# A change to a kernel

A Trainium2 kernel in raw Bass. Each change is traced through the code before it is run; then its result is given, and at the end why.

## The inputs

From the reference program:

~~~python
kernel_name = 'mk_dlrm_tower_d1_rec_r8_2c91ea'
~~~

The reference program's inputs, by name, type and shape:

~~~text
dense_ctx: float32 [1024, 16]
ids: int32 [1024, 32]
tbl_0: float32 [1250, 16]
tbl_1: float32 [125000, 16]
tbl_2: float32 [1000, 16]
tbl_3: float32 [125000, 16]
tbl_4: float32 [1000, 16]
tbl_5: float32 [12500, 16]
tbl_6: float32 [1250, 16]
tbl_7: float32 [1000, 16]
tbl_8: float32 [1000, 16]
tbl_9: float32 [125000, 16]
tbl_10: float32 [1000, 16]
tbl_11: float32 [1000, 16]
tbl_12: float32 [1250, 16]
tbl_13: float32 [125000, 16]
tbl_14: float32 [1000, 16]
tbl_15: float32 [12500, 16]
tbl_16: float32 [125000, 16]
tbl_17: float32 [1000, 16]
tbl_18: float32 [1250, 16]
tbl_19: float32 [125000, 16]
tbl_20: float32 [12500, 16]
tbl_21: float32 [1000, 16]
tbl_22: float32 [1250, 16]
tbl_23: float32 [12500, 16]
tbl_24: float32 [12500, 16]
tbl_25: float32 [125000, 16]
tbl_26: float32 [1000, 16]
tbl_27: float32 [1000, 16]
tbl_28: float32 [1000, 16]
tbl_29: float32 [1250, 16]
tbl_30: float32 [12500, 16]
tbl_31: float32 [12500, 16]
W_top1: float32 [208, 512]
b_top1: float32 [512]
W_top2: float32 [512, 256]
b_top2: float32 [256]
W_top3: float32 [256, 1]
L0_rec_W0: float32 [32, 32, 64]
L0_rec_W1: float32 [32, 64, 64]
L0_rec_W2: float32 [32, 64, 64]
~~~

## The kernel

This version passes the check below. Parts that the changes do not touch are left out, as marked.

~~~python
import concourse.bass as bass
from concourse import mybir
# ... lines 3 to 8 stand in the diff
    return 8 * "ABCD".index(COPIES[copy // 8]) + copy % 8
def cin_tower_kernel(nc, dense_t, ids, table, first_row, w_top1, b_top1, w_top2, b_top2, w_top3,
                     w0_in, w0_swapped_in, w1_in, w2_in, y_out):
    fp32, i32 = mybir.dt.float32, mybir.dt.int32
    ALU, ACT = mybir.AluOpType, mybir.ActivationFunctionType
    P = 128
    _, PERIODS, GATHERS = ids.shape
    FIELDS = len(first_row)
    EMB = table.shape[1]
    HID = w1_in.shape[2]
    CTX, BATCH = dense_t.shape
    TOP1, TOP2 = w_top1.shape[1], w_top2.shape[1]
    BT = BATCH // PERIODS
# ... lines 22 to 27 stand in the diff
    TILES = FIELDS // QUAD
    STEPS = 2 * TILES
    UNITS = 2
    QUADS = TILES // UNITS
    SUBS = 2 * PERIODS
    L0 = len(LAYER0_TILES)
    RING0 = 5
    GROUPS = [(0, 4), (4, 4)]
    FIRST = [(0, 2), (2, 2), (4, 1), (5, 3)]
    BUFFERS = 3
    LISTS = 3
    RING = 5
# ... lines 40 to 99 stand in the diff
        if value > 0:
            eng.wait_ge(sem, value)
    with ExitStack() as ctx:
        def sb(name, shape, dt=fp32):
            return ctx.enter_context(nc.sbuf_tensor(name, shape, dt))
        def ps(name, shape):
            return ctx.enter_context(nc.psum_tensor(name, shape, fp32))
        def sem(name):
            return ctx.enter_context(nc.semaphore(name))
        w0 = sb("w0", [P, L0, HID])
        w1 = sb("w1", [P, STEPS, HID])
        w2 = sb("w2", [P, STEPS, HID])
        t1a = sb("t1a", [P, TOP1])
        t1b = sb("t1b", [HID + CTX, TOP1])
        t2 = sb("t2", [P, TOP1 // P, TOP2])
        t3 = sb("t3", [P, TOP2 // P])
        b1 = sb("b1", [P, TOP1 // P])
        b2 = sb("b2", [P, TOP2 // P])
        ident = sb("ident", [P, P])
        idx = sb("idx", [P, PERIODS, GATHERS], i32)
        emb = [sb(f"emb{n}", [P, GATHERS * EMB]) for n in range(EMBS)]
        rows = sb("rows", [P, BUFFERS * TILES, N])
# ... lines 122 to 128 stand in the diff
        za = sb("za", [P, BATCH])
        zb_yv = sb("zb_yv", [P, BATCH])
        zb, yv = zb_yv[0:HID + CTX, :], zb_yv[YV:YV + 1, :]
        h1 = sb("h1", [P, TOP1 // P, 4 * BT])
        h2 = sb("h2", [P, TOP2 // P, 4 * BT])
        w0_swapped = h1[:, :, :].rearrange("p m b -> p (m b)")[:, 0:L0 * HID].rearrange("p (t k) -> p t k", k=HID)
        x1 = [ps(f"x1{n}", [P, HALF]) for n in "ab"]
        x2 = [ps(f"x2{n}", [P, HALF]) for n in "ab"]
        acc = [ps(f"acc{n}", [P, HALF]) for n in "ab"]
        acc0 = ps("acc0", [P, HALF])
# ... lines 139 to 149 stand in the diff
        s_first = [sem(f"s_first{t}") for t in range(len(FIRST))]
        s_prod0v, s_prod0p = sem("s_prod0v"), sem("s_prod0p")
        s_prod, s_used = sem("s_prod"), sem("s_used")
        s_l0 = sem("s_l0")
        s_x1 = [sem(f"s_x1{n}") for n in "ab"]
        s_x2 = [sem(f"s_x2{n}") for n in "ab"]
        s_z1, s_z2, s_z3 = sem("s_z1"), sem("s_z2"), sem("s_z3")
        s_half12, s_half3 = sem("s_half12"), sem("s_half3")
        s_za, s_zb = sem("s_za"), sem("s_zb")
        s_tower, s_act, s_y = sem("s_tower"), sem("s_act"), sem("s_y")
        def tower_cols(g):
# ... lines 161 to 179 stand in the diff
                    to = bass.AP(field_dram.tensor, (q % LISTS * LENGTH + first * 8) * N,
                                 [[HALF, 2 * count], [step * 8 * N, times], [1, HALF]])
# ... lines 182 to 191 stand in the diff
                part = bass.AP(field_dram.tensor, (q % LISTS * LENGTH + t) * N, [[N, P], [1, count * N]])
                to = slot(q, t)
                sp.dma_start(rows[:, to:to + count, :], part).then_inc(done, 16)
            def rows_in(q, g):
                t, count = GROUPS[g]
                if q >= BUFFERS:
                    sp.wait_ge(s_prod, made(2, 2 * (q - BUFFERS) + 1, 1, g))
                wait_for(sp, s_rows[g], (q - 1) * 16)
                spread_rows(q, t, count, s_rows[g])
            sp.dma_start(idx[:, :, :], ids).then_inc(s_idx, 16)
            sp.dma_start(w0[:, :, :], w0_in).then_inc(s_w0, 16)
            sp.dma_start(w0_swapped, w0_swapped_in).then_inc(s_w0, 16)
            for w, w_in in ((w1, w1_in), (w2, w2_in)):
                sp.dma_start(w[:, :, :], w_in).then_inc(s_w12, 16)
            sp.dma_start(t1a[:, :], w_top1[0:P, :]).then_inc(s_top, 16)
            sp.dma_start(t1b[:, :], w_top1[P:, :]).then_inc(s_top, 16)
            sp.dma_start(t2[:, :, :], w_top2.rearrange("(t p) n -> p t n", p=P)).then_inc(s_top, 16)
            sp.dma_start(t3[:, :], w_top3.rearrange("(t p) o -> p (t o)", p=P),
                         allow_slow_non_contiguous=True).then_inc(s_top, 16)
            sp.dma_start(b1[:, :], b_top1.rearrange("(t p) -> p t", p=P),
                         allow_slow_non_contiguous=True).then_inc(s_top, 16)
# ... lines 213 to 222 stand in the diff
                for g in range(len(GROUPS)):
                    rows_in(q, g)
            for g in range(len(TOWER)):
                sp.wait_ge(s_act, stages_before(g + 1))
                sp.dma_start(y_out[tower_cols(g), :].rearrange("b o -> o b"), yv[:, tower_cols(g)]).then_inc(s_y, 16)
            sp.wait_ge(s_y, len(TOWER) * 16)
        @block.gpsimd
        def _(pool):
            nc.gpsimd.memset(ident[:, :], 0.0).then_inc(s_ident0, 1)
# ... lines 232 to 265 stand in the diff
                if p >= 1:
# ... lines 267 to 326 stand in the diff
            def sum12(p):
                dve.wait_ge(s_half12, p + 1)
                sum_d(za[:, p * BT:(p + 1) * BT], zin12[p % 2], DH, s_za)
            def sum3(p):
                if p < LAST:
                    dve.wait_ge(s_half3, p + 1)
# ... lines 333 to 383 stand in the diff
                        mm = nc.tensor.matmul(acc[j % 2][side * HID:(side + 1) * HID, :],
                                              (w1 if layer == 1 else w2)[:, step, :],
# ... lines 386 to 404 stand in the diff
                first, count = TOWER[g]
                width = count * BT
                cols = tower_cols(g)
                parts = TOP1 // P // top1_stages(g)
                wait_for(pe, s_act, stages_before(g) + stage)
                pe.wait_ge(s_field, fields)
                if stage < top1_stages(g):
                    m = [slice((parts * stage + j) * P, (parts * stage + j + 1) * P) for j in range(parts)]
                    pe.wait_ge(s_za, first + count)
                    if last_group(g):
                        pe.wait_ge(s_z2, SUBS)
                        pe.wait_ge(s_z3, SUBS - 2)
                        for j in range(parts):
                            nc.tensor.matmul(top1_sums(g, j), t1a[:, m[j]], za[:, cols], start=True, stop=False)
                    pe.wait_ge(s_zb, first + count)
                    for j in range(parts):
                        if not last_group(g):
                            nc.tensor.matmul(top1_sums(g, j), t1a[:, m[j]], za[:, cols], start=True, stop=False)
                        mm = nc.tensor.matmul(top1_sums(g, j), t1b[:, m[j]], zb[:, cols], start=False, stop=True)
                elif stage == top1_stages(g):
                    for j in range(TOP2 // P):
                        for k in range(TOP1 // P):
                            mm = nc.tensor.matmul(tower[:, j * width:(j + 1) * width], t2[:, k, j * P:(j + 1) * P],
                                                  h1[:, k, 0:width], start=(k == 0), stop=(k == TOP1 // P - 1))
                else:
                    for k in range(TOP2 // P):
                        mm = nc.tensor.matmul(tower[0:1, 0:width], t3[:, k:k + 1], h2[:, k, 0:width],
# ... lines 432 to 455 stand in the diff
                        towers += 1
                    if (j, i) in FIELDS_AT:
                        turn_fields(FIELDS_AT[j, i], towers)
                        turned += 1
                    for k, q in SUM0.get((j, i), []):
                        layer0(k, q)
            for stage in range(stages(len(TOWER) - 1)):
# ... lines 463 to 530 stand in the diff
                act.wait_ge(s_tower, stages_before(g) + stage + 1)
                if stage < top1_stages(g):
                    for j in range(parts):
                        m = parts * stage + j
                        done = nc.scalar.activation(h1[:, m, 0:width], top1_sums(g, j), ACT.Relu,
                                                    bias=b1[:, m:m + 1])
                elif stage == top1_stages(g):
                    for j in range(TOP2 // P):
                        done = nc.scalar.activation(h2[:, j, 0:width], tower[:, j * width:(j + 1) * width], ACT.Relu,
                                                    bias=b2[:, j:j + 1])
# ... lines 541 to 580 stand in the diff
            z3(SUBS - 2)
            z3(SUBS - 1)
            for stage in range(stages(len(TOWER) - 1)):
                tower_step(len(TOWER) - 1, stage)
def kernel(**inputs):
    import numpy as np
    import concourse.bacc as bacc
    from concourse.bass_utils import run_bass_kernel_spmd
    nc = bacc.Bacc("TRN2", target_bir_lowering=False, num_devices=1)
    given = dict(inputs)
    given["dense_t"] = np.asarray(given.pop("dense_ctx")).T
    fields = np.asarray(given["ids"]).shape[1]
# ... lines 593 to 599 stand in the diff
    for name in ("L0_rec_W1", "L0_rec_W2"):
        given[name] = np.asarray(given[name])[np.tile(m, 2), h]
    w0 = np.asarray(given.pop("L0_rec_W0"))
    given["w0"], given["w0_swapped"] = np.zeros((2, 128, len(LAYER0_TILES), w0.shape[2]), w0.dtype)
    seen = set()
    for k, tile in enumerate(LAYER0_TILES):
        for q in range(128):
            a, b = field_of(q + MATES), m[q, tile]
            if (a, b) not in seen:
                given["w0"][q, k] = w0[a, b]
# ... lines 610 to 624 left out
~~~

## The check

Each version is built for the chip and then run in the instruction-level simulator with its race detector on. The run must end, and the outputs must be finite and agree with the reference within bounds. A version can fail by a data race, a semaphore race, a deadlock, NaN or inf, wrong values, a read of memory that it has not written, or a refusal by the build. The simulator fills memory that was never written with NaN and refuses most reads of bytes that still belong to an earlier tile.

## Change 1, to the kernel above

~~~diff
--- before.py
+++ after.py
@@ -3,6 +3,7 @@
 from contextlib import ExitStack
 COPIES = "CCCCDABDABDABDABCDABCDABCDABCD"
 LIST_PARTS = ((0, 16, 0, 5, 3, 4), (0, 16, 1, 16, 4, 4), (0, 16, 0, 18, 4, 3), (0, 8, 1, 0, 1, 4), (8, 8, 1, 4, 3, 4))
+HALF_PARTS = ((0, 5, 3, 4), (1, 6, 3, 4), (2, 0, 1, 4), (3, 4, 3, 4), (2, 16, 4, 4), (3, 17, 4, 4), (0, 18, 4, 3), (1, 19, 4, 3))
 LAYER0_TILES = (0, 1, 2, 3, 4)
 MATES = 104
 def field_of(copy):
@@ -22,6 +23,8 @@
     HALF = 512
     PART = HALF // 2
     N = 2 * HALF
+    BH = BT // 2
+    FOUR = GATHERS // 2
     DH = EMB // 2
     QUAD = P // FIELDS
     EMBS = 2
@@ -40,60 +43,65 @@
     YV = 96
     LENGTH = 8 * len(COPIES)
     LAST = PERIODS - 1
+    END = SUBS
     def streams(j):
-        if j == 0:
-            return [(1, 0), (1, 1)]
-        if j == SUBS - 1:
-            return [(2, j - 1), (2, j)]
-        return [(1, j + 1), (2, j - 1)]
+        if j < 4:
+            return ([(1, 0)], [(2, 0), (1, 1)], [(2, 1)], [(1, 2), (1, 3)])[j]
+        if j == END:
+            return [(2, j - 2), (2, j - 1)]
+        return [(1, j), (2, j - 2)]
     def slot_of(layer, s):
-        return max(s - 1, 0) if layer == 1 else min(s + 1, SUBS - 1)
+        if layer == 1:
+            return 3 if s == 2 else s
+        return s + 1 if s < 2 else min(s + 2, END)
+    def alone(j):
+        return j in (0, 2, END)
     def vector_units(j):
-        a, b = streams(j)
-        if 1 <= j < SUBS - 1:
-            a, b = b, a
-        if j == 1:
-            return [(*stream, half, u) for half in range(2) for stream in (a, b) for u in range(UNITS)]
-        if j == SUBS - 1:
-            return [(*stream, half, u) for stream in (a, b) for half in range(2) for u in range(UNITS)]
-        return [(*stream, half, u) for half in range(2) for u in range(UNITS) for stream in (a, b)]
-    MADE = [unit for j in range(SUBS) for unit in vector_units(j)]
+        parts = streams(j)
+        if 5 <= j < END:
+            parts = parts[::-1]
+        if j in (1, 4):
+            return [(*stream, half, u) for half in range(2) for stream in parts for u in range(UNITS)]
+        if j == END:
+            return [(*stream, half, u) for stream in parts for half in range(2) for u in range(UNITS)]
+        return [(*stream, half, u) for half in range(2) for u in range(UNITS) for stream in parts]
+    MADE = [unit for j in range(END + 1) for unit in vector_units(j)]
     def made(layer, s, half, u):
         return MADE.index((layer, s, half, u)) + 1
     def pairs_of(j, half, u):
         return 2 * UNITS * j + UNITS * half + u + 1
     def taken(layer, s, half, u):
         j = slot_of(layer, s)
-        return pairs_of(j, half, u) if j < SUBS - 1 else made(layer, s, half, u) - pairs_of(j, 0, 0) + 1
-    FIELDS_AT = {(0, 3): 2}
+        if j < END:
+            return pairs_of(j, half, u)
+        return pairs_of(j, 0, 0) + vector_units(j).index((layer, s, half, u))
+    FIELDS_AT = {(1, 3): 2}
     SUM0 = {}
     for q in range(3, PERIODS):
-        FIELDS_AT[2 * q - 5, 3] = q
+        FIELDS_AT[2 * q - 3, 3] = q
     for q in range(2, PERIODS):
-        SUM0[2 * q - 2, 1] = [(k, q) for k in range(L0)]
-    def stretches(q):
-        if q < 2:
-            return [(0, GATHERS, 0)]
-        if q == 2:
-            return [(0, 9, 0), (9, 4, pairs_of(0, 0, 0)), (13, 3, pairs_of(0, 0, 1))]
-        if q == 3:
-            return [(0, 5, pairs_of(0, 1, 0)), (5, 5, pairs_of(0, 1, 1)), (10, 6, 0)]
-        return [(0, 5, 0), (5, 5, pairs_of(2 * q - 6, 0, 1)), (10, 6, 0)]
+        SUM0[2 * q - 1, 0] = [(k, q) for k in range(3)]
+        SUM0[2 * q - 1, 1] = [(k, q) for k in range(3, L0)]
+    LATE = 3
     TOWER = [(0, 4), (4, 4), (8, 4), (12, 2), (14, 2)]
-    TOWER_AT = {(11, 1): (0, 0), (13, 1): (0, 1), (15, 1): (0, 2), (17, 1): (0, 3),
-                (19, 1): (1, 0), (21, 1): (1, 1), (23, 1): (1, 2), (25, 1): (1, 3),
-                (27, 1): (2, 0), (29, 0): (2, 1), (29, 2): (2, 2), (30, 0): (2, 3),
-                (30, 1): (3, 0), (31, 1): (3, 1), (31, 3): (3, 2)}
+    TOWER_AT = {(12, 1): (0, 0), (14, 1): (0, 1), (16, 1): (0, 2), (18, 1): (0, 3),
+                (20, 1): (1, 0), (22, 1): (1, 1), (24, 1): (1, 2), (26, 1): (1, 3),
+                (28, 1): (2, 0), (30, 0): (2, 1), (30, 2): (2, 2), (31, 0): (2, 3),
+                (31, 1): (3, 0), (32, 1): (3, 1), (32, 3): (3, 2)}
     def top1_stages(g):
         return 2 if TOWER[g][1] == 4 else 1
     def stages(g):
         return top1_stages(g) + 2
     def stages_before(g):
         return sum(stages(a) for a in range(g))
-    def on_vector(q):
-        return q < 2
-    def made_before(q, k, vector):
-        return sum(on_vector(a) == vector for a in range(q + 1) for b in range(L0) if (a, b) < (q, k))
+    def turns(q):
+        return q + 2
+    def sums0(q):
+        return (q + 1) * L0
+    def list_parts(q):
+        return 2 * len(HALF_PARTS) + (q - 1) * len(LIST_PARTS)
+    def products_ahead(q):
+        return 2 * L0 if q == 1 else (q - 2) * L0
     def slot(q, t):
         return q % BUFFERS * TILES + t
     def wait_for(eng, sem, value):
@@ -122,7 +130,7 @@
         mates = sb("mates", [P, N])
         prod0 = sb("prod0", [P, RING0, N])
         prod = sb("prod", [P, RING, QUADS, HALF])
-        base = prod0[:, 0, 0:GATHERS].bitcast(i32)
+        base = prod0[:, 0, 0:2 * GATHERS].bitcast(i32).rearrange("q (n j) -> q n j", n=2)
         zin12 = [sb(f"zin12{n}", [P, N]) for n in range(2)]
         zin3_field = sb("zin3_field", [HID + FIELDS, N])
         zin3, field = zin3_field[0:HID, :], zin3_field[HID:HID + FIELDS, :]
@@ -139,11 +147,13 @@
         spread = ps("spread", [P, HALF])
         tower = spread
         field_dram = nc.dram_tensor("field_dram", [LISTS, LENGTH, N], fp32, kind="Internal").ap()
+        half_dram = nc.dram_tensor("half_dram", [2, LENGTH, HALF], fp32, kind="Internal").ap()
         s_w0, s_w0sum, s_w12 = sem("s_w0"), sem("s_w0sum"), sem("s_w12")
         s_top, s_ctx = sem("s_top"), sem("s_ctx")
         s_idx, s_base, s_at = sem("s_idx"), sem("s_base"), sem("s_at")
         s_ident0, s_ident = sem("s_ident0"), sem("s_ident")
         s_gather = [sem(f"s_gather{n}") for n in range(EMBS)]
+        s_gather_half = [sem(f"s_gather_half{n}") for n in range(2)]
         s_turned, s_field, s_listed = sem("s_turned"), sem("s_field"), sem("s_listed")
         s_mates = sem("s_mates")
         s_rows = [sem(f"s_rows{g}") for g in range(len(GROUPS))]
@@ -161,19 +171,38 @@
             first, count = TOWER[g]
             return slice(first * BT, (first + count) * BT)
         def sums_alone(s):
-            return acc0 if s % 2 else acc[1]
+            return acc0 if s == SUBS - 1 else acc[0]
+        def by_half(x):
+            return x.rearrange("q (e s n) -> q s e n", e=2, s=2)
         def last_group(g):
             return g == len(TOWER) - 1
         def top1_sums(g, j):
             width = TOWER[g][1] * BT
-            return (spread, acc[0], *x2)[j][:, 0:width] if last_group(g) else tower[:, j * width:(j + 1) * width]
+            return (spread, acc[1], *x2)[j][:, 0:width] if last_group(g) else tower[:, j * width:(j + 1) * width]
         def x_of(layer, s):
-            return x2 if (layer, s) == (1, 1) else x1 if layer == 1 or s == SUBS - 1 else x2
+            return x2 if (layer, s) == (1, 3) else x1 if layer == 1 or s == SUBS - 1 else x2
         block = ctx.enter_context(nc.Block())
         @block.sync
         def _(sp):
+            def list_half(c):
+                sp.wait_ge(s_field, c + 1)
+                for eight, first, step, times in HALF_PARTS:
+                    to = bass.AP(half_dram.tensor, (c * LENGTH + first * 8) * HALF,
+                                 [[PART, 2 * FOUR], [step * 8 * HALF, times], [1, PART]])
+                    part = bass.AP(zin3_field[:, :].tensor, HID * N + eight * PART, [[N, 2 * FOUR], [0, times], [1, PART]])
+                    sp.dma_start(to, part).then_inc(s_listed, 16)
+                sp.wait_ge(s_listed, (c + 1) * len(HALF_PARTS) * 16)
+            def mates_half(c):
+                wait_for(sp, s_mates, c * 16)
+                part = bass.AP(half_dram.tensor, (c * LENGTH + MATES) * HALF, [[HALF, P], [1, HALF]])
+                sp.dma_start(mates[:, c * HALF:(c + 1) * HALF], part).then_inc(s_mates, 16)
+            def rows_half(c, g):
+                t, count = FIRST[g]
+                wait_for(sp, s_first[g], c * 16)
+                part = bass.AP(half_dram.tensor, (c * LENGTH + t) * HALF, [[HALF, P], [HALF, count], [1, HALF]])
+                sp.dma_start(rows[:, t:t + count, c * HALF:(c + 1) * HALF], part).then_inc(s_first[g], 16)
             def list_fields(q):
-                sp.wait_ge(s_field, q + 1)
+                sp.wait_ge(s_field, turns(q))
                 if q >= LISTS:
                     sp.wait_ge(s_prod, made(1, 2 * (q - LISTS), 0, UNITS - 1))
                 for j, count, half, first, step, times in LIST_PARTS:
@@ -182,10 +211,12 @@
                     part = bass.AP(zin3_field[:, :].tensor, (HID + 2 * j) * N + half * HALF,
                                    [[N, 2 * count], [0, times], [1, HALF]])
                     sp.dma_start(to, part).then_inc(s_listed, 16)
-                sp.wait_ge(s_listed, (q + 1) * len(LIST_PARTS) * 16)
+                sp.wait_ge(s_listed, list_parts(q + 1) * 16)
             def mates_in(q):
-                wait_for(sp, s_prod0v, made_before(q, 0, True))
-                wait_for(sp, s_prod0p, made_before(q, 0, False))
+                if q <= 2:
+                    sp.wait_ge(s_prod0v, (q + 1) * L0)
+                else:
+                    sp.wait_ge(s_prod0p, products_ahead(q))
                 part = bass.AP(field_dram.tensor, (q % LISTS * LENGTH + MATES) * N, [[N, P], [1, N]])
                 sp.dma_start(mates[:, :], part).then_inc(s_mates, 16)
             def spread_rows(q, t, count, done):
@@ -213,10 +244,11 @@
             sp.dma_start(b2[:, :], b_top2.rearrange("(t p) -> p t", p=P),
                          allow_slow_non_contiguous=True).then_inc(s_top, 16)
             sp.dma_start(zb[HID:HID + CTX, :], dense_t).then_inc(s_ctx, 16)
-            list_fields(0)
-            mates_in(0)
-            for g, (t, count) in enumerate(FIRST):
-                spread_rows(0, t, count, s_first[g])
+            for c in range(2):
+                list_half(c)
+                mates_half(c)
+                for g in range(len(FIRST)):
+                    rows_half(c, g)
             for q in range(1, PERIODS):
                 list_fields(q)
                 mates_in(q)
@@ -232,34 +264,35 @@
             pool.wait_ge(s_ident0, 1)
             nc.gpsimd.affine_select(out=ident[:, :], in_=ident[:, :], compare_op=ALU.not_equal, fill=1.0,
                                     base=0, pattern=[[-1, P]], channel_multiplier=1).then_inc(s_ident, 1)
-            def gather(q, halved=None):
+            def gather_half(c, first, count):
+                for j in range(c * FOUR + first, c * FOUR + first + count):
+                    pool.indirect_dma_start(
+                        out=emb[0][:, j * EMB:(j + 1) * EMB], out_offset=None, in_=table,
+                        in_offset=bass.IndirectOffsetOnAxis(ap=idx[:, 0, j:j + 1], axis=0)
+                    ).then_inc(s_gather_half[c], 16)
+            def gather(q, first, count):
                 if q < PERIODS:
-                    wait_for(pool, s_turned, q - EMBS + 1)
-                for n, (first, count, pairs) in enumerate(stretches(q)):
-                    if n == 2 and halved is not None:
-                        halve(halved)
-                    if q < PERIODS:
-                        wait_for(pool, s_used, pairs)
-                        for j in range(first, first + count):
-                            pool.indirect_dma_start(
-                                out=emb[q % EMBS][:, j * EMB:(j + 1) * EMB], out_offset=None, in_=table,
-                                in_offset=bass.IndirectOffsetOnAxis(ap=idx[:, q, j:j + 1], axis=0)
-                            ).then_inc(s_gather[q % EMBS], 16)
+                    if first == 0 and q >= EMBS:
+                        pool.wait_ge(s_turned, turns(q - EMBS))
+                    for j in range(first, first + count):
+                        pool.indirect_dma_start(
+                            out=emb[q % EMBS][:, j * EMB:(j + 1) * EMB], out_offset=None, in_=table,
+                            in_offset=bass.IndirectOffsetOnAxis(ap=idx[:, q, j:j + 1], axis=0)
+                        ).then_inc(s_gather[q % EMBS], 16)
             def product0(q, k):
                 t = LAYER0_TILES[k]
                 if k == 0:
-                    pool.wait_ge(s_mates, (q + 1) * 16)
+                    pool.wait_ge(s_mates, turns(q) * 16)
                 for g, (start, _) in enumerate(GROUPS):
                     if t == start:
                         pool.wait_ge(s_rows[g], q * 16)
-                wait_for(pool, s_l0, q * L0 + k - RING0 + 1)
+                pool.wait_ge(s_l0, sums0(q - 1) + k + 1)
                 nc.gpsimd.tensor_tensor(prod0[:, (q * L0 + k) % RING0, :], rows[:, slot(q, t), :], mates[:, :],
                                         ALU.mult).then_inc(s_prod0p, 1)
             def add_halves(z, done):
                 by_d = z.rearrange("k (b d) -> k b d", d=EMB)
                 nc.gpsimd.tensor_tensor(by_d[:, :, 0:DH], by_d[:, :, 0:DH], by_d[:, :, DH:EMB], ALU.add).then_inc(done, 1)
-            def halve(q):
-                p = q - 2
+            def halve(p):
                 pool.wait_ge(s_z1, p + 1)
                 pool.wait_ge(s_z2, 2 * p + 2)
                 add_halves(zin12[p % 2][:, :], s_half12)
@@ -267,60 +300,105 @@
                     pool.wait_ge(s_z3, 2 * p)
                     add_halves(zin3, s_half3)
             pool.wait_ge(s_at, 1)
-            gather(0)
+            gather_half(0, 0, 8)
+            gather_half(1, 0, 2)
             pool.wait_ge(s_turned, 1)
-            gather(1)
+            gather_half(1, 2, 6)
+            pool.wait_ge(s_at, 2)
+            gather(1, 0, 2)
+            pool.wait_ge(s_turned, 2)
+            gather(1, 2, 5)
             pool.wait_ge(s_l0, L0)
-            gather(2)
+            gather(1, 7, 5)
+            pool.wait_ge(s_used, pairs_of(0, 0, 0))
+            gather(1, 12, 4)
+            pool.wait_ge(s_used, pairs_of(0, 1, 0))
+            gather(2, 0, 5)
+            pool.wait_ge(s_turned, turns(1))
+            gather(2, 5, 5)
+            pool.wait_ge(s_used, pairs_of(1, 0, 0))
+            gather(2, 10, 6)
+            pool.wait_ge(s_used, pairs_of(1, 0, 1))
+            gather(3, 0, 5)
+            pool.wait_ge(s_turned, turns(2))
+            gather(3, 5, 5)
+            halve(0)
+            gather(3, 10, 3)
             for q in range(2, PERIODS):
-                gather(q + 1, q)
                 for k in range(L0):
                     product0(q, k)
-            halve(PERIODS)
-            halve(PERIODS + 1)
+                gather(q + 1, GATHERS - LATE, LATE)
+                gather(q + 2, 0, 4)
+                if q + 2 < PERIODS:
+                    pool.wait_ge(s_used, pairs_of(2 * q - 1, 1, 0))
+                gather(q + 2, 4, 4)
+                halve(q - 1)
+                gather(q + 2, 8, GATHERS - LATE - 8)
+            halve(LAST)
         @block.vector
         def _(dve):
             for f, row in enumerate(first_row):
-                part = slice(f // GATHERS * BT, (f // GATHERS + 1) * BT)
-                last = nc.vector.memset(base[part, f % GATHERS:f % GATHERS + 1], row)
+                part = slice(f // FOUR * BH, (f // FOUR + 1) * BH)
+                of = base[:, 0, :].rearrange("q (s j) -> q s j", s=2)
+                last = nc.vector.memset(of[part, :, f % FOUR], row)
             last.then_inc(s_base, 1)
             dve.wait_ge(s_base, 1)
             dve.wait_ge(s_idx, 16)
-            base_row = base.rearrange("q (o j) -> q o j", o=1).to_broadcast([P, PERIODS, GATHERS])
-            nc.vector.tensor_tensor(idx[:, :, :], idx[:, :, :], base_row, ALU.add).then_inc(s_at, 1)
+            nc.vector.tensor_tensor(idx[:, 0, :], idx[:, 0, :], base[:, 0, :], ALU.add).then_inc(s_at, 1)
+            for f, row in enumerate(first_row):
+                part = slice(f // GATHERS * BT, (f // GATHERS + 1) * BT)
+                last = nc.vector.memset(base[part, 1, f % GATHERS:f % GATHERS + 1], row)
+            last.then_inc(s_base, 1)
+            dve.wait_ge(s_base, 2)
+            base_row = base[:, 1:2, :].to_broadcast([P, LAST, GATHERS])
+            nc.vector.tensor_tensor(idx[:, 1:, :], idx[:, 1:, :], base_row, ALU.add).then_inc(s_at, 1)
             dve.wait_ge(s_w0, 32)
             nc.vector.tensor_tensor(w0[:, :, :], w0[:, :, :], w0_swapped, ALU.add).then_inc(s_w0sum, 1)
-            def rows_wait(q, t):
+            def rows_wait(q, t, c):
                 if q == 0:
                     for g, (start, _) in enumerate(FIRST):
                         if t == start:
-                            dve.wait_ge(s_first[g], 16)
+                            dve.wait_ge(s_first[g], (c + 1) * 16)
                 else:
                     for g, (start, _) in enumerate(GROUPS):
                         if t == start:
                             dve.wait_ge(s_rows[g], q * 16)
+            def product0_half(c, k):
+                t = LAYER0_TILES[k]
+                cols = slice(c * HALF, (c + 1) * HALF)
+                if k == 0:
+                    dve.wait_ge(s_mates, (c + 1) * 16)
+                rows_wait(0, t, c)
+                nc.vector.tensor_tensor(prod0[:, k, cols], rows[:, t, cols], mates[:, cols],
+                                        ALU.mult).then_inc(s_prod0v, 1)
             def product0(q, k):
                 t = LAYER0_TILES[k]
                 if k == 0:
-                    dve.wait_ge(s_mates, (q + 1) * 16)
-                rows_wait(q, t)
-                wait_for(dve, s_l0, q * L0 + k - RING0 + 1)
-                nc.vector.tensor_tensor(prod0[:, (q * L0 + k) % RING0, :], rows[:, slot(q, t), :], mates[:, :],
+                    dve.wait_ge(s_mates, turns(q) * 16)
+                rows_wait(q, t, 0)
+                dve.wait_ge(s_l0, sums0(q - 1) + k + 1)
+                nc.vector.tensor_tensor(prod0[:, k, :], rows[:, slot(q, t), :], mates[:, :],
                                         ALU.mult).then_inc(s_prod0v, 1)
             def outer(layer, s, half, u):
                 n = made(layer, s, half, u) - 1
                 q, c = s // 2, s % 2
-                if (layer, half, c) == (1, 0, 0):
+                if (layer, half) == (1, 0) and (c == 0 or q == 0):
                     for t in range(QUADS * u, QUADS * (u + 1)):
-                        rows_wait(q, t)
+                        rows_wait(q, t, c)
                 if u == 0:
                     dve.wait_ge((s_x1 if layer == 1 else s_x2)[half], s + 1)
                 if n >= RING:
                     dve.wait_ge(s_used, taken(*MADE[n - RING]))
                 at = slot(q, QUADS * u)
-                xs = x_of(layer, s)[half][:, :].rearrange("q (o n) -> q o n", o=1).to_broadcast([P, QUADS, HALF])
-                nc.vector.tensor_tensor(prod[:, n % RING, :, :], rows[:, at:at + QUADS, c * HALF:(c + 1) * HALF], xs,
-                                        ALU.mult).then_inc(s_prod, 1)
+                x = x_of(layer, s)[half][:, :]
+                if q == 0:
+                    to, of = prod[:, n % RING, :, :], rows[:, at:at + QUADS, c * HALF:(c + 1) * HALF]
+                    xs = x.rearrange("q (o n) -> q o n", o=1).to_broadcast([P, QUADS, HALF])
+                else:
+                    to = prod[:, n % RING, :, :].rearrange("q t (e n) -> q t e n", e=2)
+                    of = rows[:, at:at + QUADS, :].rearrange("q t (e s n) -> q s t e n", e=2, s=2)[:, c]
+                    xs = x.rearrange("q (o e n) -> q o e n", o=1, e=2).to_broadcast([P, QUADS, 2, PART])
+                nc.vector.tensor_tensor(to, of, xs, ALU.mult).then_inc(s_prod, 1)
             def sum_d(to, z, count, done):
                 nc.vector.tensor_reduce(to, z[:, :].rearrange("k (b d) -> k b d", d=EMB)[:, :, 0:count],
                                         mybir.AxisListType.X, ALU.add).then_inc(done, 1)
@@ -333,51 +411,66 @@
                 else:
                     dve.wait_ge(s_z3, 2 * p + 2)
                 sum_d(zb[0:HID, p * BT:(p + 1) * BT], zin3, DH if p < LAST else EMB, s_zb)
-            for k in range(L0):
-                product0(0, k)
-            for j in range(SUBS):
+            for j in range(END + 1):
+                if j == 0:
+                    dve.wait_ge(s_at, 2)
+                if j < 2:
+                    for k in range(L0):
+                        product0_half(j, k)
+                if j == 2:
+                    for k in range(L0):
+                        product0(1, k)
                 for i, unit in enumerate(vector_units(j)):
                     outer(*unit)
-                    if j % 2 == 1:
+                    if i == 5 and j == 3:
+                        sum12(0)
+                    if j >= 4 and j % 2 == 0:
                         if i == 5:
-                            sum12(j // 2)
-                        if i == 6 and j > 1:
-                            sum3(j // 2 - 1)
-                if j == 0:
-                    for k in range(L0):
-                        product0(1, k)
+                            sum12(j // 2 - 1)
+                        if i == 6:
+                            sum3(j // 2 - 2)
             sum3(LAST)
         @block.tensor
         def _(pe):
+            def turn(by_d, out):
+                for d in range(DH):
+                    at = d % QUAD * FIELDS
+                    mm = nc.tensor.matmul(spread[at:at + by_d.shape[2], out + d // QUAD * P:out + (d // QUAD + 1) * P],
+                                          by_d[:, d, :], ident[:, :], start=True, stop=True)
+                mm.then_inc(s_turned, 1)
+            def turn_half(c):
+                wait_for(pe, s_field, c)
+                pe.wait_ge(s_gather_half[c], FOUR * 16)
+                turn(emb[0][:, c * P:(c + 1) * P].rearrange("b (n d) -> b d n", d=DH), c * 2 * P)
             def turn_fields(q, towers):
-                wait_for(pe, s_field, q)
+                pe.wait_ge(s_field, turns(q) - 1)
                 wait_for(pe, s_act, towers)
-                pe.wait_ge(s_gather[q % EMBS], (q // EMBS + 1) * GATHERS * 16)
-                by_d = emb[q % EMBS][:, :].rearrange("b (n d) -> b d n", d=DH)
-                for d in range(DH):
-                    part = slice(d % QUAD * FIELDS, (d % QUAD + 1) * FIELDS)
-                    mm = nc.tensor.matmul(spread[part, d // QUAD * P:(d // QUAD + 1) * P], by_d[:, d, :], ident[:, :],
-                                          start=True, stop=True)
-                mm.then_inc(s_turned, 1)
-            def contract(to, w, operand, first, last):
+                pe.wait_ge(s_gather[q % EMBS], (q + 1) // 2 * GATHERS * 16)
+                turn(emb[q % EMBS][:, :].rearrange("b (n d) -> b d n", d=DH), 0)
+            def layer0_half(c, k):
+                pe.wait_ge(s_prod0v, c * L0 + k + 1)
+                nc.tensor.matmul(acc0[c * HID:(c + 1) * HID, :], w0[:, k, :], prod0[:, k, c * HALF:(c + 1) * HALF],
+                                 start=(k == 0), stop=(k == L0 - 1)).then_inc(s_l0, 1)
+            def layer0(k, q):
+                pe.wait_ge(s_prod0v if q == 1 else s_prod0p, products_ahead(q) + k + 1)
+                if k == 0:
+                    pe.wait_ge(s_x1[1], 2 * q)
+                    pe.wait_ge(s_z1, q)
                 for c in range(2):
-                    mm = nc.tensor.matmul(to[c * HID:(c + 1) * HID, :], w, operand[:, c * HALF:(c + 1) * HALF],
-                                          start=first, stop=last)
-                return mm
-            def layer0(k, q):
-                if on_vector(q):
-                    pe.wait_ge(s_prod0v, made_before(q, k, True) + 1)
-                else:
-                    pe.wait_ge(s_prod0p, made_before(q, k, False) + 1)
-                if k == 0:
-                    wait_for(pe, s_x1[1], 2 * q)
-                    wait_for(pe, s_z1, q)
-                contract(acc0, w0[:, k, :], prod0[:, (q * L0 + k) % RING0, :], k == 0, k == L0 - 1).then_inc(s_l0, 1)
+                    mm = nc.tensor.matmul(acc0[c * HID:(c + 1) * HID, :].rearrange("h (e n) -> h e n", e=2), w0[:, k, :],
+                                          by_half(prod0[:, k, :])[:, c], start=(k == 0), stop=(k == L0 - 1))
+                mm.then_inc(s_l0, 1)
             def outer(j, half, u):
                 units = [(*stream, half, u) for stream in streams(j)]
                 pe.wait_ge(s_prod, max(made(*unit) for unit in units))
-                if (half, u) == (0, 0) and j >= 2:
-                    pe.wait_ge(s_x2[1], j)
+                if (half, u) == (0, 0):
+                    if j == 3:
+                        pe.wait_ge(s_z2, 2)
+                        pe.wait_ge(s_z3, 1)
+                    if j == 4:
+                        pe.wait_ge(s_z3, 2)
+                    if j == 3 or j >= 5:
+                        pe.wait_ge(s_x2[1], 2 if j == 3 else j - 1)
                 for i in range(QUADS):
                     step = half * TILES + QUADS * u + i
                     for side, (layer, s, _, _) in enumerate(units):
@@ -386,19 +479,22 @@
                                               prod[:, (made(layer, s, half, u) - 1) % RING, i, :],
                                               start=(step == 0), stop=(step == STEPS - 1))
                 mm.then_inc(s_used, 1)
-            def outer_alone(s, half, u):
-                n = made(2, s, half, u) - 1
+            def outer_alone(layer, s, half, u):
+                n = made(layer, s, half, u) - 1
                 pe.wait_ge(s_prod, n + 1)
                 if (half, u) == (0, 0):
-                    if s % 2 == 0:
+                    if (layer, s) == (2, 1):
+                        pe.wait_ge(s_x2[1], 1)
+                        pe.wait_ge(s_z2, 1)
+                    if s == SUBS - 2:
                         pe.wait_ge(s_x2[1], SUBS - 1)
-                    else:
+                    if s == SUBS - 1:
                         pe.wait_ge(s_z1, PERIODS)
                 for i in range(QUADS):
                     step = half * TILES + QUADS * u + i
                     for c in range(2):
-                        mm = nc.tensor.matmul(sums_alone(s)[c * HID:(c + 1) * HID, 0:PART],
-                                              w2[:, step, :], prod[:, n % RING, i, c * PART:(c + 1) * PART],
+                        mm = nc.tensor.matmul(sums_alone(s)[c * HID:(c + 1) * HID, 0:PART], (w1 if layer == 1 else w2)[:, step, :],
+                                              prod[:, n % RING, i, c * PART:(c + 1) * PART],
                                               start=(step == 0), stop=(step == STEPS - 1))
                 mm.then_inc(s_used, 1)
             def tower_step(g, stage, fields):
@@ -432,24 +528,28 @@
                                               start=(k == 0), stop=(k == TOP2 // P - 1))
                 mm.then_inc(s_tower, 1)
             pe.wait_ge(s_ident, 1)
-            turn_fields(0, 0)
+            turn_half(0)
+            turn_half(1)
             pe.wait_ge(s_w0sum, 1)
             for k in range(L0):
-                layer0(k, 0)
-            turn_fields(1, 0)
+                layer0_half(0, k)
             pe.wait_ge(s_w12, 32)
-            pe.wait_ge(s_top, 6 * 16)
-            pe.wait_ge(s_ctx, 16)
-            towers, turned = 0, 2
-            for j in range(SUBS):
-                for i in range(2 * UNITS if j < SUBS - 1 else 4 * UNITS):
-                    if j < SUBS - 1:
+            towers, turned = 0, 3
+            for j in range(END + 1):
+                if j == 1:
+                    for k in range(L0):
+                        layer0_half(1, k)
+                    turn_fields(1, 0)
+                    pe.wait_ge(s_top, 6 * 16)
+                    pe.wait_ge(s_ctx, 16)
+                if j == 2:
+                    for k in range(L0):
+                        layer0(k, 1)
+                for i in range(4 * UNITS if j == END else 2 * UNITS):
+                    if alone(j):
+                        outer_alone(*vector_units(j)[i])
+                    else:
                         outer(j, i // UNITS, i % UNITS)
-                    else:
-                        outer_alone(*vector_units(j)[i][1:])
-                    if (j, i) == (0, 2 * UNITS - 1):
-                        for k in range(L0):
-                            layer0(k, 1)
                     if (j, i) in TOWER_AT:
                         g, stage = TOWER_AT[j, i]
                         tower_step(g, stage, turned)
@@ -463,68 +563,81 @@
                 tower_step(len(TOWER) - 1, stage, turned)
         @block.scalar
         def _(act):
+            def fields_half(c):
+                act.wait_ge(s_turned, c + 1)
+                wait_for(act, s_listed, c * len(HALF_PARTS) * 16)
+                by_d = field[0:2 * FOUR, :].rearrange("n (f g d b) -> n d g f b", f=QUAD, g=DH // QUAD, b=BH)
+                turned = spread[:, c * 2 * P:(c + 1) * 2 * P].rearrange("q (g f b) -> q g f b", f=QUAD, b=BH)
+                for d in range(QUAD):
+                    last = nc.scalar.activation(by_d[:, d, :, :, :], turned[d * FIELDS:d * FIELDS + 2 * FOUR, :, :, :],
+                                                ACT.Copy)
+                last.then_inc(s_field, 1)
             def fields_out(q):
-                act.wait_ge(s_turned, q + 1)
-                wait_for(act, s_listed, q * len(LIST_PARTS) * 16)
-                by_d = field[:, :].rearrange("n (f g d b) -> n d g f b", f=2, g=DH // QUAD, b=BT)
-                turned = spread[:, 0:2 * P].rearrange("q (g f b) -> q g f b", f=2, b=BT)
+                act.wait_ge(s_turned, turns(q))
+                act.wait_ge(s_listed, list_parts(q) * 16)
+                by_d = field[:, :].rearrange("n (f g d b) -> n d g f b", f=4, g=DH // QUAD, b=BH)
+                turned = spread[:, 0:2 * P].rearrange("q (g f b) -> q g f b", f=4, b=BH)
                 for d in range(QUAD):
                     last = nc.scalar.activation(by_d[:, d, :, :, :], turned[d * FIELDS:(d + 1) * FIELDS, :, :, :], ACT.Copy)
                 last.then_inc(s_field, 1)
-            def relu_twice(to, src, done):
-                for h in range(2):
-                    last = nc.scalar.activation(to[h * HID:(h + 1) * HID, :], src, ACT.Relu)
+            def relu_twice(to, sums, done):
+                for cols, src in sums:
+                    for h in range(2):
+                        last = nc.scalar.activation(to[h * HID:(h + 1) * HID, cols], src, ACT.Relu)
                 last.then_inc(done, 1)
-            def relu_changed_over(to, src, done):
-                for block in range(P // FIELDS):
-                    of = (block + 1) % 2 * FIELDS
-                    last = nc.scalar.activation(to[block * FIELDS:(block + 1) * FIELDS, :], src[of:of + FIELDS, :],
-                                                ACT.Relu)
+            def relu_changed_over(to, sums, done):
+                for cols, src in sums:
+                    for block in range(P // FIELDS):
+                        of = (block + 1) % 2 * FIELDS
+                        last = nc.scalar.activation(to[block * FIELDS:(block + 1) * FIELDS, cols], src[of:of + FIELDS, :],
+                                                    ACT.Relu)
                 last.then_inc(done, 1)
-            def relu_by_d(to, src, c, count):
-                by_d = to.rearrange("k (b d) -> k d b", d=EMB)
-                return nc.scalar.activation(by_d[:, c * count:(c + 1) * count, :], src.rearrange("k (d b) -> k d b", b=BT),
-                                            ACT.Relu)
+            def relu_by_d(to, s, sums):
+                by_d = to.rearrange("k (s b d) -> k s d b", s=2, d=EMB)
+                for cols, src in sums:
+                    last = nc.scalar.activation(by_d[:, s % 2, cols.start // BH:cols.stop // BH, :],
+                                                src.rearrange("k (d b) -> k d b", b=BH), ACT.Relu)
+                return last
             def layer0_of(s):
-                return acc0[s % 2 * HID:(s % 2 + 1) * HID, :]
-            def stream_of(layer, s):
+                return [(slice(0, HALF), acc0[s % 2 * HID:(s % 2 + 1) * HID, :])]
+            def sums_of(layer, s):
                 j = slot_of(layer, s)
+                if alone(j):
+                    return [(slice(c * PART, (c + 1) * PART), sums_alone(s)[c * HID:(c + 1) * HID, 0:PART])
+                            for c in range(2)]
                 side = streams(j).index((layer, s))
-                return acc[j % 2][side * HID:(side + 1) * HID, :]
+                return [(slice(0, HALF), acc[j % 2][side * HID:(side + 1) * HID, :])]
             def input1(s, half):
-                if s >= 2:
-                    act.wait_ge(s_prod, made(1, 0 if s == 2 else s - 1, half, UNITS - 1))
+                if s >= 1:
+                    last = (2, 1) if s == 3 else (1, 2) if s == 4 else (1, s - 1)
+                    act.wait_ge(s_prod, made(*last, half, UNITS - 1))
                 if half == 0:
-                    act.wait_ge(s_l0, (s // 2 + 1) * L0)
+                    act.wait_ge(s_l0, (s + 1) * L0 if s < 2 else sums0(s // 2))
                     relu_twice(x_of(1, s)[0], layer0_of(s), s_x1[0])
                 else:
                     relu_changed_over(x_of(1, s)[1], layer0_of(s), s_x1[1])
             def input2(s, half):
                 act.wait_ge(s_used, taken(1, s, 1, UNITS - 1))
-                last = (1, 1) if s == 0 else (1, s) if s == SUBS - 1 else (2, s - 1)
-                act.wait_ge(s_prod, made(*last, half, UNITS - 1))
+                if s >= 1:
+                    last = (1, 3) if s == 2 else (1, s) if s == SUBS - 1 else (2, s - 1)
+                    act.wait_ge(s_prod, made(*last, half, UNITS - 1))
                 if half == 0:
-                    relu_twice(x_of(2, s)[0], stream_of(1, s), s_x2[0])
-                else:
-                    relu_changed_over(x_of(2, s)[1], stream_of(1, s), s_x2[1])
+                    relu_twice(x_of(2, s)[0], sums_of(1, s), s_x2[0])
+                else:
+                    relu_changed_over(x_of(2, s)[1], sums_of(1, s), s_x2[1])
             def z1(q):
                 if q >= 2:
                     act.wait_ge(s_za, q - 1)
-                for c in range(2):
-                    last = relu_by_d(zin12[q % 2][0:HID, :], layer0_of(2 * q + c), c, DH)
+                for s in (2 * q, 2 * q + 1):
+                    last = relu_by_d(zin12[q % 2][0:HID, :], s, layer0_of(s))
                 last.then_inc(s_z1, 1)
             def z2(s):
                 act.wait_ge(s_used, taken(1, s, 1, UNITS - 1))
-                relu_by_d(zin12[s // 2 % 2][HID:P, :], stream_of(1, s), s % 2, DH).then_inc(s_z2, 1)
+                relu_by_d(zin12[s // 2 % 2][HID:P, :], s, sums_of(1, s)).then_inc(s_z2, 1)
             def z3(s):
                 act.wait_ge(s_used, taken(2, s, 1, UNITS - 1))
                 wait_for(act, s_zb, s // 2)
-                if slot_of(2, s) < SUBS - 1:
-                    last = relu_by_d(zin3, stream_of(2, s), s % 2, DH)
-                else:
-                    for c in range(2):
-                        last = relu_by_d(zin3, sums_alone(s)[c * HID:(c + 1) * HID, 0:PART], s % 2 * 2 + c, DH // 2)
-                last.then_inc(s_z3, 1)
+                relu_by_d(zin3, s, sums_of(2, s)).then_inc(s_z3, 1)
             def tower_step(g, stage):
                 width = TOWER[g][1] * BT
                 parts = TOP1 // P // top1_stages(g)
@@ -541,40 +654,50 @@
                 else:
                     done = nc.scalar.activation(yv[:, tower_cols(g)], tower[0:1, 0:width], ACT.Copy)
                 done.then_inc(s_act, 1)
-            fields_out(0)
+            fields_half(0)
+            fields_half(1)
             input1(0, 0)
+            input1(0, 1)
+            input2(0, 0)
             input1(1, 0)
             fields_out(1)
-            input1(0, 1)
+            input2(0, 1)
             input1(1, 1)
             z1(0)
+            z2(0)
             act.wait_ge(s_top, 6 * 16)
-            input2(0, 0)
-            input2(0, 1)
+            input2(1, 0)
+            fields_out(2)
+            input2(1, 1)
+            z2(1)
+            z3(0)
             input1(2, 0)
-            fields_out(2)
             input1(2, 1)
+            input1(3, 0)
             z1(1)
-            z2(0)
-            z2(1)
-            for j in range(1, SUBS):
-                if j >= 2:
+            input1(3, 1)
+            z3(1)
+            input1(4, 0)
+            input2(2, 0)
+            z2(2)
+            for j in range(4, END + 1):
+                input2(j - 2, 1)
+                if j < END:
+                    input1(j, 1)
+                else:
+                    input2(j - 1, 0)
                     input2(j - 1, 1)
-                    if j < SUBS - 1:
-                        input1(j + 1, 1)
-                    if j == SUBS - 1:
-                        input2(j, 0)
-                        input2(j, 1)
-                    z2(j)
-                    z3(j - 2)
-                    if (j - 1, 3) in FIELDS_AT:
-                        fields_out(FIELDS_AT[j - 1, 3])
-                    if j % 2 == 1 and j < SUBS - 1:
-                        z1(j // 2 + 1)
-                if j < SUBS - 1:
-                    input2(j, 0)
-                if j < SUBS - 2:
-                    input1(j + 2, 0)
+                if (j - 1, 3) in FIELDS_AT:
+                    fields_out(FIELDS_AT[j - 1, 3])
+                z2(j - 1)
+                if j >= 5:
+                    z3(j - 3)
+                if j % 2 == 0 and j < END:
+                    z1(j // 2)
+                if j < END:
+                    input2(j - 1, 0)
+                if j < END - 1:
+                    input1(j + 1, 0)
                 for i in range(4 * UNITS):
                     if (j, i) in TOWER_AT:
                         tower_step(*TOWER_AT[j, i])
@@ -593,7 +716,9 @@
     tables = [np.asarray(given.pop(f"tbl_{f}")) for f in range(fields)]
     given["table"] = np.concatenate(tables)
     first_row = [sum(len(t) for t in tables[:f]) for f in range(fields)]
-    given["ids"] = np.asarray(given["ids"]).reshape(16, 64, 2, 16).transpose(2, 1, 0, 3).reshape(128, 16, 16)
+    ids = np.asarray(given["ids"])
+    given["ids"] = ids.reshape(16, 64, 2, 16).transpose(2, 1, 0, 3).reshape(128, 16, 16)
+    given["ids"][:, 0, :] = ids[0:64].reshape(2, 32, 4, 8).transpose(2, 1, 0, 3).reshape(128, 16)
     p, s = np.arange(128)[:, None], np.arange(16)[None, :]
     m = np.array([[field_of(a + t) for t in range(8)] for a in range(128)])
     h = p % 32 + 32 * ((p // 32 + s // 8) % 2)
~~~

### Trace

1. The hunks in order.
 - HALF_PARTS, BH=16 (BT=32), FOUR=8, END=32.
 - New `streams`, `slot_of`, `alone`, `vector_units`, `taken`; new FIELDS_AT, SUM0, TOWER_AT; new counters `turns`, `sums0`, `list_parts`, `products_ahead`.
 - `base` widened to two lists of 16; `half_dram` and `s_gather_half` added; `sums_alone` moved to acc[0]/acc0; top1_sums uses acc[1]; x_of moves (1,3) to x2.
 - SP: half lists, mates and rows of period 0.
 - Pool: explicit gather order. Vector: half products and new sum order. PE: half turns, half layer 0, `outer_alone` for slots 0, 2 and 32. ACT: new order.
 - Host: ids of period 0 permuted.

2. Slots. Slot 0 is (1,0); slot 1 is (2,0),(1,1); slot 2 is (2,1); slot 3 is (1,2),(1,3); slot 4 is (1,4),(2,2); slot 31 is (1,31),(2,29); slot 32 is (2,30),(2,31). `slot_of(1,2)`=3, (1,3)=3, (1,4)=4; `slot_of(2,0)`=1, (2,1)=2, (2,2)=4, (2,30)=32, (2,31)=min(33,32)=32. All agree.
 `pairs_of(j,half,u)`=4j+2half+u+1 counts one `s_used` per PE unit, alone or paired, so 128 before slot 32. For slot 32, `taken` gives pairs_of(32,0,0)=129 plus the index: the first unit yields 129. Right.

3. Does the prod ring (5) deadlock? MADE: slot 0 indices 0..3, slot 1 indices 4..11, slot 2 12..15, slot 3 16..23. In slot 1 the order is half 0: (2,0)u0,(2,0)u1,(1,1)u0,(1,1)u1. Index 4 has no ring wait. Index 6, the first (1,1), needs the slot of index 1, used 2. PE's slot 1 first unit needs max made = 7. Index 7 needs index 2 used (3), index 8 index 3 (4), index 9 index 4, which is (2,0)0,0: used 5, after made 7. Closed.
 Slot 3 is interleaved: (1,2)u0,(1,3)u0,... at most two per pair, fitting five.
 Slot 4 is stream-major per half: (1,4)u0,u1,(2,2)u0,u1; PE's unit 0 needs index 26. Index 26 needs index 21, of slot 3. Closes.

4. Do X tiles get overwritten early? x1 belongs to layer 1 except (1,3), and to (2,31). Layer 1 writers into x1: 0,1,2,4,5,... `input1(4)` waits for (1,2). `input1(3)` into x2 waits for (2,1). `input2(2)` into x2 waits for (1,3). `input2(0)` is the first x2 writer. `input1(s)` otherwise waits for (1,s-1). Sound. For s=31 input2 waits for (1,31), the last x1 user. The wait counts `s_prod` of the exact half, and DVE increments on completion.

5. acc banks. Slot 0 alone writes acc[0] for (1,0) since s=0; slot 1 acc[1]; slot 2 acc[0]; slot 3 acc[1]; slot 4 acc[0]; slot 32 acc[0] for s=30 and acc0 for s=31.
 Slot 2 needs ACT done with (1,0): `input2(0,*)` by `s_x2[1]`≥1 and z2(0) by `s_z2`≥1. Present.
 Slot 3 overwrites (2,0),(1,1): waits z2≥2, z3≥1, x2[1]≥2. Present.
 Slot 4 overwrites (2,1): z3≥2. Present.
 Slot 5 overwrites (1,2),(1,3): x2[1]≥4 means `input2(3,1)` done; in ACT it comes at j=5, after z2(2). z2(3) is at j=4. z3 of slot 3: none. Then slot 6 overwrites (1,4),(2,2): x2[1]≥5 is `input2(4,1)` at j=6, after z3(2) at j=5. Good.
 Slot 32: x2[1]≥31 is `input2(30,1)`, at j=32 first, after z3(28) at j=31. Slot 30 holds (1,30),(2,28). Good.

6. Is ACT's read in flight when PE or DVE is concurrent in the same bank? `input2(0,0)` reads acc[0] after used 4. PE is then in slot 1 on acc[1]. z2(1) and z3(0) read acc[1] while PE is in slot 2 on acc[0]. acc0: `layer0_half(0,k)` writes partitions 0..63; `input1(0)` reads after s_l0≥5. `layer0_half(1)` writes partitions 64..127, other quadrants, while z1/input1(0,1) read 0..63. The Trainium skill's PSUM page states that different quadrants do not collide and the clearing is per quadrant. Closed.
 `layer0(k,1)` waits x1[1]≥2 and z1≥1, so both inputs and z1(0) have finished.
 For q=2, x1[1]≥4 and z1≥2 at slot 3: ACT runs `input1(3,1)` after z1(1), needing s_prod of (2,1) half 1, slot 2. Made earlier. Good.

7. spread/tower bank. `turn_half(0)` writes columns 0..255, rows for quadrant groups; `turn_half(1)` waits `s_field`≥1, so ACT's read is over. `turn_fields(1)` waits s_field≥2. Halves: by_d has 16 rows (n=FOUR·EMB/DH=16) at partitions 32d. ACT reads 16 rows at 32d, all written. Column bounds: DH//QUAD·P=256, c offset 256, within 512. For q≥1, columns 0..255 with 32 rows. Fine.

8. Lists. HALF_PARTS has 8 DMAs, each 16; list_parts(1)=16 matches two halves, and list_parts(q+1) adds 5 each. `fields_out(1)` waits list_parts(1)·16=256, so zin3_field rows are free. Half field has [n, f·g·d·b] of 4·2·4·16=512 times? QUAD=4, DH=8·QUAD/4: g·d=DH=EMB/2. With 256 columns of spread = g·f·b·n... g=2, f·b=P=128 gives f=8 if b=16.

9. Correction to step 8: P=128=f·b with BH=16 requires f=8, while FIELDS=32 gives QUAD=128//32=4 and `f=QUAD`=4 with b=16 gives 64; yet full `fields_out` formerly had f=2,b=BT with the same P, so BT=64. BATCH is then 64·16=1024, matching ids reshaped (16,64,...). So BT=64, BH=32, f=4: 4·32=128. Full: f=4, b=32 too. A full row is 4·g·d·32=1024, so g·d=8=DH, EMB=16. HALF list rows: field row of 8 eights at PART=256 each?

10. HALF_PARTS eight indexes up to 3, and N/PART=4 per row; f=4 with g·d·b=256. It fits. Half rows 0..15 hold (field n of 8, two d halves): each eight gives 16 blocks of 256 into 8 rows of 512. The source's partitions `2*FOUR` pair with destination step PART. Consistent with ids `[0:64].reshape(2,32,4,8).transpose(2,1,0,3)`: partition is f·32+b, second is s·8+j. `base[:,0]` sets both s columns for f//8 on partitions BH·(f//8). Agrees. Coverage in copies of COPIES: eights C,D,A,B indices 2,3,0,1. C is at 0..3 and 16,20,24,28; D at 4,7,10,13,17,...,29? The string "CCCC DAB DAB DAB DAB CDAB CDAB CDAB" needs counting: CCCC(0-3) DAB(4-6) DAB(7-9) DAB(10-12) DAB(13-15) C(16)DAB(17-19) C(20) ... as printed "CCCCDABDABDABDABCDABCDABCDABCD": C16 D17 A18 B19 C20 D21 A22 B23 C24 D25 A26 B27 C28 D29. HALF_PARTS: A at 5,8,11,14 and 18,22,26; B 6.. and 19,23,27; C 0..3, 16..28; D 4..13, 17..29. All 30 covered.

11. Order of data. Half 0 holds samples s=0 with d-major inside each field; period 0 columns are then per half 512 = 32 samples × 16 d. For q≥1, columns are f,d,b with `e s n`: f=4 → field halves e and sample s? A full row has f (batch block 0..3 = field-half 2 × sample-half 2), then d·b=256. `by_half` picks (e) as first and s second: partition e·64+s·32+b from ids transposed (2,64). Consistent. `relu_by_d` writes (s,b,d) with 32 samples, 8 entries per 256 columns. Cols 0..512 over BH=32 gives d 0..15. That is all 16 d. Good.

12. DVE waits. `sum12(0)` at slot 3 i=5 waits halve(0), behind gathers waiting `turns(2)`=4 turns: FIELDS_AT (1,3)=2, PE slot 1. That turn needs gather(2), whose last part waits pairs_of(1,0,0)=5. Its gate `s_field`≥3 is fields_out(1), issued before `input2(0,1)`. No cycle. halve(0) needs z2≥2, z1≥1: slot 1 data. Fine.
 Steady: FIELDS_AT (3,3)=3 needs gather(3) complete, including LATE 3 after product0(2,·), which need sums0(1)+k+1=15+k s_l0 from slot 2. `mates_in(2)` waits s_prod0v≥15. Mates q=2 needs list 2 after field 4. fields_out(2) precedes input2(1,1). Good. SUM0 for q=2 sits at (3,0),(3,1), wanting the Pool products: not dependent on later PE work; Pool's halve(0) needs slot 1 only. Closed.
 gather semaphores: q=1 uses emb[1], 1·16·16; q=2 emb[0], (3//2)=1; q=3, 2. Period 0 uses separate semaphores. Right.

13. `gather(2,0,5)` waits `s_turned`≥2, emb[0] free; `gather(3)` waits 3. For zin: z1(q) waits s_za≥q-1 for q≥2. zin3: z3(2) waits s_zb≥1; sum3(0) is at slot 4 i=6, after s_half3≥1, which halve(1) gives, following product0(2) and gather(4) waiting turned 4 and s_used pairs_of(3,1,0)=15. halve(1) needs z2≥4, z1≥2, z3≥2. z2(3) is in ACT's j=4 iteration after `input2(2,1)` and `input1(4,1)`: these need s_prod of (1,3) half 1 and (1,2) half 1, slot 3. fields_out(3) needs the turn at (3,3), and list 2. Then z2(3). DVE's sum12(1) at slot 4 i=5 waits here; units 0..3 are half 0, units 4,5 (1,4) half 1 need x1[1]≥5, done. No cycle.

14. `base` in prod0[0:32 columns] is read by the idx add; product0_half(0,0) writes prod0[:,0,0:512] on the same DVE. The wait `s_at`≥2 at j==0 orders it. w0_swapped in h1 is read under s_w0sum; tower writes h1 far later behind PE.
 rows of period 1 in slot 8.. are distinct. rows_half(1) uses the other columns.
 At the end, top1_sums uses spread, acc[1], x2 while slot 32 uses acc[0], acc0. x2 is last read by (2,30); z2 count 32 and z3≥30 cover acc[1] at slot 31: (1,31),(2,29). x2's (2,30) reads are covered by zb/za? x2 is written only once `s_za`≥16 and z3≥30; s_za's sum12(15) belongs to slot 32 i=5, after (2,30)'s four units on DVE's in-order queue. Closed.

15. The riskiest new access is PE's slot 3 overwrite of acc[1], closed by `pe.wait_ge(s_z2, 2)`, `s_z3, 1` and `s_x2[1]` 2. No failure follows from the traced lines; the forecast is a pass, with residual risk in the dense wait order of ACT and Pool.

Verdict before the run: it passes the check (chance of passing: 73 in 100).

### Result

The version failed with a data race.

~~~text
PsumBankConflict: PSUM bank conflict (core 0): Activation READ(acc0) and the earlier PE WRITE(acc0) both use PSUM bank 6, partitions 0-31, and nothing orders them: the earlier instruction is PE instruction #115 and engine Activation is only synchronized with PE instructions through #106.
Prior Instruction I-2409 :  PE Matmult wait:S[s_prod0v]>=15 out=[dt.float32@acc0_set:[[512, 64], [1, 512]]] in=[dt.float32@prod0_set+4096:[[5120, 128], [512, 2], [1, 256]], dt.float32@w0_set+256:[[320, 128], [1, 64]]] start_tensor_calc=False stop_tensor_calc=True tile_size=(128, 64) tile_position=(0, 0) 
Current Instruction I-4194 : ACT Activation wait:S[s_l0]>=10 out=[dt.float32@x1a_set:[[512, 64], [1, 512]]] in=[dt.float32@acc0_set:[[512, 64], [1, 512]], 0, 1, 0] func=ActivationFunctionType.Relu 
~~~

## Trying a fix

The message sets ACT's read of acc0 rows 0 to 63 into x1a, waiting for s_l0 at 10, against PE's layer0(4, 1), which waits for s_prod0v at 15. The read is `input1(2, 0)`. Period 0 now increments s_l0 twice per tile, ten times in all, so period 1 brings it to 15. The new `sums0(q)` returns (q + 1) * 5, for q ≥ 1 the count before period q: `sums0(1)` is 10, already reached by `layer0_half`. Both `product0` waits need that value, since `sums0(q - 1) + k + 1` is exactly layer0(k, q - 1) done for q ≥ 2, and `layer0_half(1, k)` done for q = 1. Only `input1` needs the count after its period, so it must ask for `sums0(s // 2 + 1)`. Raising `sums0` itself would make each product wait for its own sum. The same line covers every later period.

~~~diff
--- before.py
+++ after.py
@@ -613,5 +613,5 @@
                     act.wait_ge(s_prod, made(*last, half, UNITS - 1))
                 if half == 0:
-                    act.wait_ge(s_l0, (s + 1) * L0 if s < 2 else sums0(s // 2))
+                    act.wait_ge(s_l0, (s + 1) * L0 if s < 2 else sums0(s // 2 + 1))
                     relu_twice(x_of(1, s)[0], layer0_of(s), s_x1[0])
                 else:
~~~

`input1(2, 0)` now waits for 15, `input1(4, 0)` for 20, and s = 30 for 85, which equals the final total 10 + 15 * 5. The new risk is a cycle: `input1(4, 0)` holds ACT until PE passes (3, 1), but those sums need only earlier ACT work, `input1(3, 1)` and `z1(1)`, and Pool products whose lists come before it. The odd slots from 5 on follow the same order. A second fault hidden behind this early one remains possible. Chance of passing: 77 in 100.

The patched version passed the check.

The run confirms that the patch cures the fault: the period-1 sums now precede `input1(2, 0)`. The patched version was not run on a chip. It adds no order beyond the missing one and gives up no part of the change; the printed code shows no other place to mend. The forecast's "need only earlier ACT work" and Pool products is too narrow: PE's queue also puts those sums behind `outer(3, 0, 0)`, which needs Vector's products.

## Why change 1 failed

A reader of a PSUM sum must be ordered after the last matmul of that sum; here, for s ≥ 2, `input1` can get that from a wait for the count of `s_l0` at the end of its own period. Before the change `input1` computed that as `(s // 2 + 1) * L0`, exact while every period made one increment per tile. The ACT waits in front do not replace it: `z3(0)` needs `s_used` at 8, the end of slot 1, `fields_out(2)` needs `s_turned` at 4, the turn at (1, 3), and PE issues `layer0(k, 1)` after both.

A chip would be exposed too: ACT may read stale or partial sums, and the Trainium skill's PSUM page says that a TensorE write and a ScalarE read in one bank and quadrant at once raise `PSUM_COLLISION`. Not run on a chip.

The trace in hindsight. Step 6 went wrong. It wrote "`layer0(k,1)` waits x1[1]≥2 and z1≥1, so both inputs and z1(0) have finished", which checks only that PE does not overwrite acc0 before ACT has read it. The opposite direction, ACT reading after PE's sums, was checked only for period 0 ("after s_l0≥5"); the changed wait for s≥2 was not evaluated.

Step 12 held the expression and misread it: "15+k s_l0 from slot 2". For q=2, `sums0(q - 1) + k + 1` is 11+k. Evaluated correctly it runs from 11 to 15 over period 1's five sums, which shows where that period ends. Step 15's "No failure follows from the traced lines" is false for the same reason: `input1(2, 0)` waits only for 10.

Step 1's BT=32 and BH=16, carried into step 8, were also wrong; step 9 corrected them to 64 and 32. Step 6 also let `z1` read only partitions 0..63; `z1(0)` reads both halves of acc0, and is safe because it follows `input1(1, 0)`, which waits for all of period 0. Step 11 took the `e` of `by_half` for the field half; in a listed row it is the half of d, as `list_fields` writes two 512-column blocks from the two d-half partitions of a field. None of these slips caused the failure.

To carry over. When a change splits one period's work so that a shared semaphore gains extra increments, recount each wait on that semaphore, and settle whether a new counting helper means "before" or "after" the period. Check producer before reader as well as reader before overwrite for each reused PSUM bank.
